# A change to a kernel

A Trainium2 kernel in raw Bass. Each change is traced through the code before it is run; then its result is given, and at the end why.

## The inputs

The reference program's inputs, by name, type and shape:

~~~text
x: float32 [8, 256, 512]
cond_2048: float32 [8, 512]
L0_cond_W_emb: float32 [512, 1024]
L0_cond_b_emb: float32 [1024]
L0_cond_g_norm: float32 [512]
L0_cond_W_qkv: float32 [512, 1536]
L0_cond_g_q: float32 [32]
L0_cond_g_k: float32 [32]
L0_cond_W_out: float32 [512, 512]
L1_cond_Wq: float32 [16, 256, 16]
L1_cond_Wk: float32 [16, 256, 16]
L1_cond_Wv: float32 [16, 256, 16]
L1_cond_Wo: float32 [256, 256]
~~~

## The kernel

This version passes the check below. Parts that the changes do not touch are left out, as marked.

~~~python
import concourse.bass as bass
from concourse import mybir
from contextlib import ExitStack
B, N, D, H, HD = 8, 256, 512, 16, 32
P = 128
NT = N // P
KC = D // P
G = 4
NG = H // G
NP = H // 2
S1, DK = 512, 16
ET, QT = N // P, S1 // P
SHIFT_ROW = 3 * HD
PAIR = 7 * HD
ODD = 3 * HD
EPS = 1e-6
NEG = 1e30
QKV_SLOTS = {0: 0, 1: 1, 2: 2, 3: 3, 4: 4, 5: 5}
STACK_SLOTS = {6: (0, 1), 7: (2, 3), 8: (4, 5), 9: (6, 7), 12: (8, 9), 13: (10, 11)}
STACK3_SLOTS = {0: (12, 13), 1: (14, 15)}
MAX_SLOTS = {8: (0, 1), 9: (2, 3), 10: (None, 4), 11: (5, 6), 12: (7,), 14: (8, 9), 15: (10, 11)}
MAX3_SLOTS = {2: (None, 12), 3: (13,), 4: (14,), 5: (15,)}
MAX_T_SLOTS = {6: 1, 14: 0}
XT_SLOTS = {10: 0, 11: 1}
WOUT_SLOTS = {6: 0, 7: 1}
PROJ1_SLOTS = {8: 0, 9: 1}
SCORE1_SLOTS = {10: 0, 11: 1, 12: 2, 13: 3}
E1T_SLOTS = {12: 0, 13: 1, 14: 2, 15: 3}
PV1_SLOTS = {13: 0, 14: 1, 15: 2}
NORM_SLOTS = {2: 0, 3: 1, 4: 2, 5: 3}
HI_SLOTS = {3: 0, 4: 1, 5: 2, 6: 3}
O_SPLIT_SLOTS = {8: 0, 9: 1, 13: 2}
PLACE_SLOT = 14
F32 = mybir.dt.float32
F32R = mybir.dt.float32r
ACT = mybir.ActivationFunctionType
ALU = mybir.AluOpType
AX = mybir.AxisListType
def at(batch, per_batch, more):
    return batch * per_batch + more
def wait(eng, sem, value):
    if not isinstance(value, int) or value > 0:
        eng.wait_ge(sem, value)
def maxima_of(slot, k, batch, slots):
    heads = slots.get(slot, ())[k:k + 1] if batch is not None else ()
    return [h for h in heads if h is not None]
def settle(eng, count, batch):
    if not isinstance(batch, int):
        eng.sem_inc(count, 1)
def f32(ap):
    return ap.bitcast(F32)
def build(nc, x, cond, W_emb, b_emb, g_norm, W_qkv, g_q, g_k, W_out, L1_Wq, L1_Wk, L1_Wv, L1_Wo, out):
    ctx = ExitStack()
    with ctx:
        def sb(name, shape, dt=F32, where=ctx):
            return where.enter_context(nc.sbuf_tensor(name, shape, dt))
        def sem(name):
            return ctx.enter_context(nc.semaphore(name))
# ... lines 59 to 93 left out
        x_in = sb("x_in", [P, NT, D])
# ... lines 95 to 111 left out
        x1 = sb("x1", [P, NT, D])
        mask_bc = sb("mask_bc", [P, S1])
# ... lines 114 to 117 left out
        kv1 = sb("kv1", [112, S1])
# ... lines 119 to 122 left out
        e1_hi = sb("e1_hi", [P, QT, P], F32R)
        e1_lo = sb("e1_lo", [P, QT, P], F32R)
        def bank(name):
            return ctx.enter_context(nc.psum_tensor(name, [P, 512], F32))
        ps_logit = [bank(f"ps_logit{k}") for k in range(2)]
        ps_max = [bank(f"ps_max{k}") for k in range(2)]
        ps_o = bank("ps_o")
        ps_a, ps_b, ps_c = bank("ps_a"), bank("ps_b"), bank("ps_c")
        s_cond, s_rows, s_wout, s_wo1, s_w1, s_gains = map(
            sem, ["s_cond", "s_rows", "s_wout", "s_wo1", "s_w1", "s_gains"])
        s_wemb = [sem(f"s_wemb{k}") for k in range(KC)]
        s_wqkv = [sem(f"s_wqkv{k}") for k in range(KC)]
        s_x, s_resid, s_mask, s_out = map(sem, ["s_x", "s_resid", "s_mask", "s_out"])
        s_shift = [sem(f"s_shift{k}") for k in range(2)]
        s_const, s_ident, s_condT, s_condT_sb, s_mod_ps, s_mod_b, s_mod, s_wsplit, s_w1sb, s_wo1sb, s_gain = map(
            sem, ["s_const", "s_ident", "s_condT", "s_condT_sb", "s_mod_ps", "s_mod_b", "s_mod", "s_wsplit",
                  "s_w1sb", "s_wo1sb", "s_gain"])
        s_mod_rows, s_modT = sem("s_mod_rows"), sem("s_modT")
        s_whi, s_ones, s_ones1, s_wdiag = sem("s_whi"), sem("s_ones"), sem("s_ones1"), sem("s_wdiag")
        p_xT, p_qkv, p_stack, p_max, p_maxT, p_logit, p_o, p_wout = map(
            sem, ["p_xT", "p_qkv", "p_stack", "p_max", "p_maxT", "p_logit", "p_o", "p_wout"])
        p_proj1, p_vT, p_score1, p_eT, p_o1, p_out1 = map(
            sem, ["p_proj1", "p_vT", "p_score1", "p_eT", "p_o1", "p_out1"])
        a_xms, a_xln, a_xy, a_xnT, a_raw, a_sq, a_ln, a_y, a_v, a_hi, a_stack, a_e, a_ohi = map(
            sem, ["a_xms", "a_xln", "a_xy", "a_xnT", "a_raw", "a_sq", "a_ln", "a_y", "a_v", "a_hi",
                  "a_stack", "a_e", "a_ohi"])
        a_oln, a_oy = map(sem, ["a_oln", "a_oy"])
        a_q1, a_vT, a_v1, a_e1, a_e1hi, a_sums = map(sem, ["a_q1", "a_vT", "a_v1", "a_e1", "a_e1hi", "a_sums"])
        v_ms, v_nt, v_y, v_qkn, v_stack, v_max, v_shift, v_oy, v_o, v_x1 = map(
            sem, ["v_ms", "v_nt", "v_y", "v_qkn", "v_stack", "v_max", "v_shift", "v_oy", "v_o",
                  "v_x1"])
        v_q1, v_k1, v_v1, v_score1, v_e1lo, v_head1, v_x2 = map(
            sem, ["v_q1", "v_k1", "v_v1", "v_score1", "v_e1lo", "v_head1", "v_x2"])
# ... lines 156 to 158 left out
        g_pad0, g_pad, g_k1hi, g_k1lo = map(sem, ["g_pad0", "g_pad", "g_k1hi", "g_k1lo"])
        passed_pool, passed_sp, passed_dve, passed_pe = map(
            sem, ["passed_pool", "passed_sp", "passed_dve", "passed_pe"])
        block = ctx.enter_context(nc.Block())
        def steps(eng, step):
            step(None, None, None, None, 0)
            step(None, None, None, 0, 1)
            step(None, None, 0, 1, 2)
            step(None, 0, 1, 2, 3)
            with eng.Fori(2, B - 2) as i:
                step(i - 2, i - 1, i, i + 1, i + 2)
            step(B - 4, B - 3, B - 2, B - 1, None)
            step(B - 3, B - 2, B - 1, None, None)
            step(B - 2, B - 1, None, None, None)
            step(B - 1, None, None, None, None)
        @block.sync
        def _(sp):
            sp.dma_start(cond_in[:], cond).then_inc(s_cond, 16)
            sp.dma_start(rows_in[0:8, :], b_emb.rearrange("(c p) -> c p", p=P)).then_inc(s_rows, 16)
            sp.dma_start(rows_in[8:12, :], g_norm.rearrange("(c p) -> c p", p=P)).then_inc(s_rows, 16)
            w_emb_v = W_emb.rearrange("(c p) n -> p c n", p=P)
            def load_x(n):
                if not isinstance(n, int) or n > 0:
                    sp.wait_ge(p_xT, at(n, 2, 0))
                settle(sp, passed_sp, n)
                sp.dma_start(x_in[:], x[n].rearrange("(t p) d -> p t d", p=P)).then_inc(s_x, 16)
            def load_weights():
                for c in range(KC):
                    sp.dma_start(w_emb_in[:, c], w_emb_v[:, c]).then_inc(s_wemb[c], 16)
                w_qkv_v = W_qkv.rearrange("(c p) n -> p c n", p=P)
                for c in range(KC):
                    sp.dma_start(w_qkv_in[:, c], w_qkv_v[:, c]).then_inc(s_wqkv[c], 16)
                sp.dma_start(gq_bc[:], g_q.partition_broadcast(P)).then_inc(s_gains, 16)
                sp.dma_start(gk_bc[:], g_k.partition_broadcast(P)).then_inc(s_gains, 16)
                sp.dma_start(w_out_in[:], W_out.rearrange("(c p) n -> p c n", p=P)).then_inc(s_wout, 16)
                for k in range(2):
                    sp.dma_start(wo1_in[k * DK:(k + 1) * DK],
                                 L1_Wo.rearrange("(j i) n -> i j n", i=DK)).then_inc(s_wo1, 16)
                for k, w in enumerate((L1_Wq, L1_Wk, L1_Wv)):
                    sp.dma_start(w1_in[:, k], w[1].rearrange("(e p) d -> p e d", p=P)).then_inc(s_w1, 16)
            def shift_rows(half, batch):
                wait(sp, v_shift, at(batch, 2, half + 1))
                settle(sp, passed_sp, batch)
                h0 = half * (H // 2)
                wait(sp, p_logit, at(batch, H, -(H // 2)) if half == 0 else at(batch, H, 0))
                settle(sp, passed_sp, batch)
                for t in range(NT):
                    sp.dma_start(
                        f32(q_stack[SHIFT_ROW:SHIFT_ROW + 1, h0:h0 + H // 2, t * P:(t + 1) * P]),
                        f32(shift_T[half][t * (H // 2):(t + 1) * (H // 2), :]),
                    ).then_inc(s_shift[half], 16)
            def step(r, l, b, f, n):
                if n is not None:
                    load_x(n)
                    if isinstance(n, int) and n == 0:
                        load_weights()
                if l is not None and isinstance(l, int) and l == 0:
                    sp.wait_ge(s_wsplit, KC + 1)
                    sp.wait_ge(s_wo1sb, 1)
                    sp.wait_ge(s_w1sb, 7)
                if l is not None:
                    wait(sp, v_head1, at(l, 12, 0))
                    settle(sp, passed_sp, l)
                    wait(sp, v_k1, at(l, 1, 0))
                    settle(sp, passed_sp, l)
                    wait(sp, g_pad, at(l, 1, 0))
                    settle(sp, passed_sp, l)
                    sp.dma_start(mask_bc[:], cond[l].partition_broadcast(P)).then_inc(s_mask, 16)
                if r is not None:
                    sp.wait_ge(v_x2, at(r, 2, 2))
                    settle(sp, passed_sp, r)
                    sp.dma_start(out[r].rearrange("(t p) d -> p t d", p=P), x1[:]).then_inc(s_out, 16)
                if l is not None:
                    wait(sp, s_out, at(l, 16, 0))
                    settle(sp, passed_sp, l)
                    sp.dma_start(x1[:], x[l].rearrange("(t p) d -> p t d", p=P)).then_inc(s_resid, 16)
                if b is not None:
                    shift_rows(1, b)
                if f is not None:
                    shift_rows(0, f)
            steps(sp, step)
            sp.wait_ge(s_out, 16 * B)
        @block.gpsimd
        def _(pool):
            g = nc.gpsimd
# ... lines 244 to 253 left out
            def copy(dst, src):
                return g.tensor_scalar(dst, src, 1.0, 0.0, ALU.mult, ALU.add)
            def gains():
                pool.wait_ge(s_gains, 32)
                g.tensor_tensor(gain_bc[:], gq_bc[:], gk_bc[:], ALU.mult).then_inc(s_gain, 1)
                pool.wait_ge(s_gain, 1)
                g.tensor_scalar(gain_bc[:], gain_bc[:], HD ** -0.5, 0.0, ALU.mult, ALU.add).then_inc(s_gain, 1)
                pool.wait_ge(s_gain, 2)
            def stack_ones():
                pool.wait_ge(s_mod_ps, 2 * KC)
                pool.wait_ge(s_wsplit, KC)
                g.memset(f32(k_stack[SHIFT_ROW:SHIFT_ROW + 1, :, :]), 1.0).then_inc(s_ones, 1)
                pool.wait_ge(s_ones, 1)
            def out_diagonal():
                pool.wait_ge(s_wout, 16)
                for c in range(KC):
                    block_c = w_out_in[:, c, c * P:(c + 1) * P]
                    g.tensor_tensor(block_c, block_c, ident, ALU.add).then_inc(s_wdiag, 1)
            def layer1_weights():
                pool.wait_ge(s_w1, 48)
                for k in range(3):
                    g.tensor_copy(wq1[:, :, 32 * k:32 * k + DK], w1_in[:, 0]).then_inc(s_w1sb, 1)
                    g.tensor_copy(wk1[:, :, 32 * k:32 * k + DK], w1_in[:, 1]).then_inc(s_w1sb, 1)
                g.tensor_copy(wq1[:, :, 96:96 + DK], w1_in[:, 2]).then_inc(s_w1sb, 1)
            def modulation(n):
                wait(pool, a_xnT, at(n, 4, 0))
                settle(pool, passed_pool, n)
                pool.wait_ge(s_mod, 2)
                g.tensor_copy(mod_cur[:], mod_all[:, n]).then_inc(g_mod, 1)
            def x_normalise(n):
                pool.wait_ge(a_xy, at(n, 1, 1))
                settle(pool, passed_pool, n)
                g.tensor_tensor(x_t[:], x_y[:], x_y[:], ALU.mult).then_inc(g_xn, 1)
                g.tensor_scalar(x_ms[:], x_ms[:], 1.0, EPS, ALU.mult, ALU.add).then_inc(g_xn, 1)
                pool.wait_ge(g_xn, at(n, 5, 2))
                g.tensor_tensor(x_t[:], x_ms[:], x_t[:], ALU.mult).then_inc(g_xn, 1)
                pool.wait_ge(g_xn, at(n, 5, 3))
                settle(pool, passed_pool, n)
                g.tensor_scalar(x_t[:], x_t[:], -0.5, 1.5, ALU.mult, ALU.add).then_inc(g_xn, 1)
                pool.wait_ge(g_xn, at(n, 5, 4))
                g.tensor_tensor(x_y[:], x_y[:], x_t[:], ALU.mult).then_inc(g_xn, 1)
                pool.wait_ge(g_xn, at(n, 5, 5))
                settle(pool, passed_pool, n)
                for t in range(NT):
                    g.tensor_scalar(x_in[:, t], x_in[:, t], x_y[:, t:t + 1], 0.0, ALU.mult, ALU.add).then_inc(g_x, 1)
            def x_split(n):
                pool.wait_ge(a_xnT, at(n, 4, 4))
# ... lines 301 to 307 left out
            def v_place(f, part):
                pool.wait_ge(a_v, at(f, 2, 2))
                settle(pool, passed_pool, f)
                wait(pool, p_o, at(f, H, -4) if part == 0 else at(f, H, 0))
                settle(pool, passed_pool, f)
                pairs = slice(0, 6) if part == 0 else slice(6, NP)
                for t in range(NT):
                    src = v_raw[:, t].rearrange("p (m k d) -> p m k d", k=2, d=HD)
                    for k in range(2):
                        ins = copy(v_pad[:, t, pairs, 4 * k * HD:(4 * k + 1) * HD], src[:, pairs, k])
                ins.then_inc(g_vpad, 1)
            def k_gain(f, t):
                pool.wait_ge(a_sq, at(f, 4, 2 * t + 2))
                k = qk_raw[:, t, 1].rearrange("p (h d) -> p h d", d=HD)
                gain = gain_bc[:].unsqueeze(1).to_broadcast([P, H, HD])
                g.tensor_tensor(k, k, gain, ALU.mult).then_inc(g_kgain, 1)
            def split(f, j):
                t, k = j // 2, j % 2
# ... lines 326 to 332 left out
            def o_lo_part(b, grp):
                pool.wait_ge(a_ohi, at(b, NG, grp + 1))
                g.tensor_tensor(o_lo[:, grp], o_n[grp % 2][:], f32(o_hi[:, grp]), ALU.subtract).then_inc(g_olo, 1)
            def mask_bias(l):
                pool.wait_ge(s_mask, at(l, 16, 16))
                settle(pool, passed_pool, l)
                wait(pool, v_score1, at(l, 4, 0))
                settle(pool, passed_pool, l)
                g.tensor_scalar(pad_bias[:], mask_bc[:], -1.0, 1.0, ALU.mult, ALU.add).then_inc(g_pad0, 1)
                pool.wait_ge(g_pad0, at(l, 1, 1))
                settle(pool, passed_pool, l)
                g.tensor_scalar(pad_bias[:], pad_bias[:], NEG, 0.0, ALU.mult, ALU.add).then_inc(g_pad, 1)
            def k1_split(l):
                pool.wait_ge(v_k1, at(l, 1, 1))
                settle(pool, passed_pool, l)
                copy(k1, kv1[0:96]).then_inc(g_k1hi, 1)
                pool.wait_ge(g_k1hi, at(l, 1, 1))
                g.tensor_tensor(k1[64:96], kv1[64:96], f32(k1[64:96]), ALU.subtract).then_inc(g_k1lo, 1)
                pool.wait_ge(g_k1lo, at(l, 1, 1))
            def step(r, l, b, f, n):
                if f is not None and isinstance(f, int) and f == 0:
                    gains()
                    stack_ones()
                if n is not None and isinstance(n, int) and n == 0:
                    x_normalise(n)
                    modulation(n)
                for s in range(H):
                    if b is not None and s == 0:
                        v_place(b, 1)
                    if l is not None and s == 1:
                        o_lo_part(l, NG - 1)
                    if f is not None and s in (1, 3):
                        k_gain(f, s // 2)
                    if f is not None and s in HI_SLOTS:
                        split(f, HI_SLOTS[s])
                    if l is not None and s == 4:
                        mask_bias(l)
                    if l is not None and s == 9:
                        k1_split(l)
                    if b is not None and s in O_SPLIT_SLOTS:
                        o_lo_part(b, O_SPLIT_SLOTS[s])
                    if n is not None and s == 8 and not (isinstance(n, int) and n == 0):
                        x_normalise(n)
                        modulation(n)
                    if n is not None and s == 12:
                        x_split(n)
                    if f is not None and s == PLACE_SLOT:
                        v_place(f, 0)
                if f is not None and isinstance(f, int) and f == 0:
                    out_diagonal()
                    layer1_weights()
            steps(pool, step)
        @block.scalar
        def _(act):
# ... lines 387 to 389 left out
            def weights_hi(c):
                act.wait_ge(s_wqkv[c], 16)
                a.activation(wqkv_hi[:, c], w_qkv_in[:, c], ACT.Copy).then_inc(s_whi, 1)
            def wout_hi_part():
                act.wait_ge(s_wdiag, KC)
                a.activation(wout_hi[:], w_out_in[:], ACT.Copy).then_inc(s_whi, 1)
            def x_squares(n, t):
                act.wait_ge(s_x, at(n, 16, 16))
                wait(act, g_x, at(n, 2, 0))
                wait(act, v_ms, at(n, 4, 0))
                a.activation(xn_T[:, 2 * t:2 * t + 2].rearrange("p c n -> p (c n)"), x_in[:, t], ACT.Square,
                             scale=D ** -0.5, accum_out=x_ms[:, t:t + 1]).then_inc(a_xms, 1)
            def x_rsqrt(n):
                act.wait_ge(a_xms, at(n, 2, 2))
                wait(act, g_x, at(n, 2, 0))
                a.activation(x_y[:], x_ms[:], ACT.Ln, bias=eps_col[:]).then_inc(a_xln, 1)
                act.wait_ge(a_xln, at(n, 1, 1))
                a.activation(x_y[:], x_y[:], ACT.Exp, scale=-0.5).then_inc(a_xy, 1)
            def modulate(n, j):
                act.wait_ge(g_mod, at(n, 1, 1))
                act.wait_ge(p_xT, at(n, 2, j + 1))
                for c in (2 * j, 2 * j + 1):
                    a.activation(xn_T[:, c], ps_a[:, (c % 2) * N:(c % 2 + 1) * N], ACT.Identity,
                                 scale=mod_cur[:, c:c + 1], bias=mod_cur[:, KC + c:KC + c + 1]).then_inc(a_xnT, 1)
            def qk_out(f, j):
                t, k = j // 2, j % 2
                act.wait_ge(p_qkv, at(f, 6, j + 1))
                wait(act, g_split, at(f, 8, 0))
                a.activation(qk_raw[:, t, k], ps_a[:], ACT.Copy).then_inc(a_raw, 1)
            def qk_square(f, j):
                t, k = j // 2, j % 2
                act.wait_ge(a_raw, at(f, 4, j + 1))
                if j < 2:
                    act.wait_ge(g_xlo, at(f, 1, 1))
                else:
                    act.wait_ge(v_ms, at(f, 4, j - 1))
                a.activation(squares[j % 2], qk_raw[:, t, k], ACT.Square, scale=HD ** -0.5).then_inc(a_sq, 1)
            def qk_rsqrt(f, j):
                act.wait_ge(v_ms, at(f, 4, j + 1))
                wait(act, v_qkn, at(f, 4, 0))
                a.activation(head_y[:, j], head_ms[:, j], ACT.Ln, bias=eps_col[:]).then_inc(a_ln, 1)
                act.wait_ge(a_ln, at(f, 4, j + 1))
                a.activation(head_y[:, j], head_y[:, j], ACT.Exp, scale=-0.5).then_inc(a_y, 1)
            def qk_hi(f, j):
                t, k = j // 2, j % 2
                act.wait_ge(v_qkn, at(f, 4, j + 1))
                wait(act, p_stack, at(f, 4 * NG, 0))
                a.activation(qk_split[:, k, t, :, 0:HD], qk_raw[:, t, k].rearrange("p (h d) -> p h d", d=HD),
                             ACT.Copy).then_inc(a_hi, 1)
            def v_out(f, t):
                act.wait_ge(p_qkv, at(f, 6, 5 + t))
                wait(act, g_vpad, at(f, 2, 0))
                a.activation(v_raw[:, t], ps_a[:], ACT.Copy).then_inc(a_v, 1)
            def stack_out(f, j, ps):
                grp, k, t = j // 4, j // 2 % 2, j % 2
                dst = (q_stack, k_stack)[k]
                act.wait_ge(p_stack, at(f, 4 * NG, j + 1))
                a.activation(dst[0:SHIFT_ROW, grp * G:(grp + 1) * G, t * P:(t + 1) * P],
                             ps[0:SHIFT_ROW, :].rearrange("p (h n) -> p h n", h=G), ACT.Copy).then_inc(a_stack, 1)
            def exp(b, h):
                act.wait_ge(p_logit, at(b, H, h + 1))
                wait(act, p_o, at(b, H, h - 1))
                a.activation(e[h % 2][:].rearrange("p t n -> p (t n)"), ps_logit[h % 2][:],
                             ACT.Exp).then_inc(a_e, 1)
            def o_reciprocal(b, pair):
                grp, k = pair // 2, pair % 2
                act.wait_ge(p_o, at(b, H, 2 * pair + 2))
                wait(act, g_olo, at(b, NG, grp - 1))
                o = o_n[grp % 2][k * 2 * HD:(k + 1) * 2 * HD, :]
                a.activation(o, ps_o[2 * HD:4 * HD, 0:N], ACT.Ln).then_inc(a_oln, 1)
                act.wait_ge(a_oln, at(b, NP, pair + 1))
                a.activation(o, o, ACT.Exp, scale=-1.0).then_inc(a_oy, 1)
            def o_hi_part(b, grp):
                act.wait_ge(v_o, at(b, NP, 2 * grp + 2))
                wait(act, p_wout, at(b, 2, 0))
                a.activation(o_hi[:, grp], o_n[grp % 2][:], ACT.Copy).then_inc(a_ohi, 1)
            def q1_out(l):
                act.wait_ge(p_proj1, at(l, 2, 1))
                wait(act, p_score1, at(l, 4, 0))
                a.activation(q1, ps_c[0:96, :], ACT.Copy, scale=-(DK ** -0.5)).then_inc(a_q1, 1)
                wait(act, p_vT, at(l, 1, 0))
                a.activation(kv1[96:112], ps_c[96:112, :], ACT.Copy).then_inc(a_vT, 1)
            def v1_hi(l):
                act.wait_ge(p_vT, at(l, 1, 1))
                wait(act, p_o1, at(l, 4, 0))
                a.activation(v1[:, :, 0:DK], ps_b[:, 0:QT * DK].rearrange("p (t d) -> p t d", d=DK),
                             ACT.Copy).then_inc(a_v1, 1)
            def exp1(l, q):
                act.wait_ge(v_score1, at(l, 4, q + 1))
                a.activation(e1[q % 2][:], e1[q % 2][:], ACT.Exp, scale=-1.0,
                             bias=min1[:, q:q + 1]).then_inc(a_e1, 1)
            def e1_hi_out(l, q):
                act.wait_ge(p_eT, at(l, 4, q + 1))
                wait(act, p_o1, at(l, 4, q))
                a.activation(e1_hi[:].rearrange("p t n -> p (t n)"), ps_b[:], ACT.Copy).then_inc(a_e1hi, 1)
            def sums1_out(l, q):
                act.wait_ge(p_o1, at(l, 4, q + 1))
                if q == 0:
                    act.wait_ge(g_k1lo, at(l, 1, 1))
                a.activation(sums1[:, q * P:(q + 1) * P], ps_c[0:4 * DK, 0:P], ACT.Copy).then_inc(a_sums, 1)
            def step(r, l, b, f, n):
                if n is not None and isinstance(n, int) and n == 0:
                    x_squares(n, 0)
                    x_squares(n, 1)
                    x_rsqrt(n)
                    weights_hi(0)
                    weights_hi(1)
                if f is not None and isinstance(f, int) and f == 0:
                    act.wait_ge(s_gain, 2)
                for s in range(H):
                    if b is not None:
                        exp(b, s)
                    if s == 0 and l is not None:
                        o_reciprocal(l, NP - 1)
                    if b is not None and s % 2 == 0 and s >= 2:
                        o_reciprocal(b, s // 2 - 1)
                    if r is not None and s == 0:
                        sums1_out(r, 3)
                    if l is not None and s in PV1_SLOTS:
                        sums1_out(l, PV1_SLOTS[s])
                    if f is not None and QKV_SLOTS.get(s, 9) < 4:
                        qk_out(f, QKV_SLOTS[s])
                    if f is not None and 4 <= QKV_SLOTS.get(s, 9) < 6:
                        v_out(f, QKV_SLOTS[s] - 4)
                    if b is not None and s in STACK3_SLOTS:
                        stack_out(b, STACK3_SLOTS[s][0], ps_b)
                    if f is not None and s in STACK_SLOTS:
                        stack_out(f, STACK_SLOTS[s][0], ps_a)
                    if l is not None:
                        if s == 8:
                            q1_out(l)
                        if s == 10:
                            v1_hi(l)
                        if s in E1T_SLOTS:
                            e1_hi_out(l, E1T_SLOTS[s])
                        if s - 1 in SCORE1_SLOTS:
                            exp1(l, SCORE1_SLOTS[s - 1])
                    if f is not None and s in NORM_SLOTS:
                        qk_rsqrt(f, NORM_SLOTS[s])
                    if f is not None and QKV_SLOTS.get(s, 9) < 4:
                        qk_square(f, QKV_SLOTS[s])
                    if l is not None and s == 1:
                        o_hi_part(l, NG - 1)
                    if f is not None and s in HI_SLOTS:
                        qk_hi(f, HI_SLOTS[s])
                    if b is not None and s in O_SPLIT_SLOTS:
                        o_hi_part(b, O_SPLIT_SLOTS[s])
                    if n is not None and not (isinstance(n, int) and n == 0):
                        if s in (5, 6):
                            x_squares(n, s - 5)
                        if s == 7:
                            x_rsqrt(n)
                    if n is not None and s in XT_SLOTS:
                        modulate(n, XT_SLOTS[s])
                if n is not None and isinstance(n, int) and n == 0:
                    weights_hi(2)
                    weights_hi(3)
                if f is not None and isinstance(f, int) and f == 0:
                    wout_hi_part()
            steps(act, step)
        @block.vector
        def _(dve):
# ... lines 552 to 556 left out
            def all_modulations():
                dve.wait_ge(s_condT_sb, 2)
                dve.wait_ge(s_mod_ps, 2 * KC)
                for half in range(2):
                    v.tensor_copy(mod_rows[:, half * D:(half + 1) * D],
                                  (ps_b, ps_c)[half][0:B, :]).then_inc(s_mod_rows, 1)
                dve.wait_ge(s_modT, 1)
                v.tensor_tensor(mod_all[:].rearrange("p b c -> p c b"),
                                ps_b[:, 0:2 * KC * B].rearrange("p (c b) -> p c b", b=B),
                                biasgain_T[:, 0:8].unsqueeze(2).to_broadcast([P, 8, B]), ALU.add).then_inc(s_mod_b, 1)
                dve.wait_ge(s_mod_b, 1)
                v.tensor_scalar(mod_all[:, :, 0:KC], mod_all[:, :, 0:KC], 1.0, None, ALU.add).then_inc(s_mod, 1)
                dve.wait_ge(s_mod, 1)
                v.tensor_tensor(mod_all[:, :, 0:KC], mod_all[:, :, 0:KC],
                                biasgain_T[:, 8:12].unsqueeze(1).to_broadcast([P, B, KC]), ALU.mult).then_inc(s_mod, 1)
            def weights_lo(c):
                dve.wait_ge(s_whi, c + 1)
                v.tensor_tensor(wqkv_lo[:, c], w_qkv_in[:, c], f32(wqkv_hi[:, c]), ALU.subtract).then_inc(s_wsplit, 1)
            def more_weights():
                dve.wait_ge(s_whi, KC + 1)
                v.tensor_tensor(wout_lo[:], w_out_in[:], f32(wout_hi[:]), ALU.subtract).then_inc(s_wsplit, 1)
                dve.wait_ge(s_wo1, 32)
                v.tensor_reduce(wo1, wo1_in[:].rearrange("i j n -> i n j"), AX.X, ALU.add).then_inc(s_wo1sb, 1)
                dve.wait_ge(s_wsplit, KC + 1)
                dve.wait_ge(s_wo1sb, 1)
                dve.wait_ge(s_w1sb, 7)
                v.memset(f32(v1[:, :, 2 * DK:]), 1.0).then_inc(s_ones1, 1)
            def newton(y, ms, t, count, seen):
                v.tensor_tensor(t, y, y, ALU.mult).then_inc(count, 1)
                dve.wait_ge(count, seen(1))
                v.scalar_tensor_tensor(out=t, in0=ms, scalar=EPS, in1=t, op0=ALU.add, op1=ALU.mult).then_inc(count, 1)
                dve.wait_ge(count, seen(2))
                v.tensor_scalar(t, t, -0.5, 1.5, ALU.mult, ALU.add).then_inc(count, 1)
                dve.wait_ge(count, seen(3))
                return v.tensor_tensor(y, y, t, ALU.mult)
            def mean_squares(f, j):
                dve.wait_ge(a_sq, at(f, 4, j + 1))
                v.tensor_reduce(head_ms[:, j], squares[j % 2].rearrange("p (h d) -> p h d", d=HD),
                                AX.X, ALU.add).then_inc(v_ms, 1)
            def qk_norm(f, j):
                t, k = j // 2, j % 2
# ... lines 598 to 604 left out
                v.tensor_tensor(val, val, head_y[:, j].unsqueeze(2).to_broadcast([P, H, HD]),
                                ALU.mult).then_inc(v_qkn, 1)
            def stack_out(f, j, ps):
                grp, k, t = j // 4, j // 2 % 2, j % 2
                dst = (q_stack, k_stack)[k]
                dve.wait_ge(p_stack, at(f, 4 * NG, j + 1))
                v.tensor_copy(dst[0:SHIFT_ROW, grp * G:(grp + 1) * G, t * P:(t + 1) * P],
                              ps[0:SHIFT_ROW, :].rearrange("p (h n) -> p h n", h=G)).then_inc(v_stack, 1)
            def row_max(b, h):
                dve.wait_ge(p_max, at(b, H, h + 1))
                v.tensor_reduce(maxima[:, h // 8, :, h % 8], ps_max[h % 2][:].rearrange("p (t n) -> p t n", t=NT),
                                AX.X, ALU.max).then_inc(v_max, 1)
            def shift_out(batch, half):
                dve.wait_ge(p_maxT, at(batch, 2, half + 1))
                wait(dve, s_shift[half], at(batch, 32, 0))
                v.tensor_scalar(shift_T[half][:], (ps_a, ps_b)[half][0:H, 0:P], -1.0, None, ALU.mult).then_inc(v_shift, 1)
            def o_norm(b, pair):
                grp, k = pair // 2, pair % 2
                dve.wait_ge(a_oy, at(b, NP, pair + 1))
                o = o_n[grp % 2][k * 2 * HD:(k + 1) * 2 * HD, :]
                sums, dens = ps_o[0:2 * HD, 0:N], ps_o[2 * HD:4 * HD, 0:N]
                v.scalar_tensor_tensor(out=dens, in0=dens, scalar=-1.0, in1=o, op0=ALU.mult,
                                       op1=ALU.mult).then_inc(v_oy, 1)
                v.tensor_tensor(o, sums, o, ALU.mult).then_inc(v_oy, 1)
                dve.wait_ge(v_oy, at(b, 2 * NP, 2 * pair + 2))
                v.scalar_tensor_tensor(out=o, in0=dens, scalar=2.0, in1=o, op0=ALU.add,
                                       op1=ALU.mult).then_inc(v_o, 1)
            def x1_out(l, t):
                dve.wait_ge(p_wout, at(l, 2, t + 1))
                dve.wait_ge(s_resid, at(l, 16, 16))
                v.tensor_tensor(x1[:, t], ps_c[:], x1[:, t], ALU.add).then_inc(v_x1, 1)
            def q1_lo(l):
                dve.wait_ge(a_q1, at(l, 1, 1))
                dve.wait_ge(a_vT, at(l, 1, 1))
                v.scalar_tensor_tensor(out=q1[32:64], in0=ps_c[32:64, :], scalar=-(DK ** -0.5),
                                       in1=f32(q1[32:64]), op0=ALU.mult, op1=ALU.subtract).then_inc(v_q1, 1)
            def k1_mask(l):
                dve.wait_ge(p_proj1, at(l, 2, 2))
                dve.wait_ge(s_mask, at(l, 16, 16))
                wait(dve, v_head1, at(l, 12, 0))
                v.tensor_tensor(kv1[0:96], ps_b[0:96, :], mask_bc[0:96, :], ALU.mult).then_inc(v_k1, 1)
            def v1_lo(l):
                dve.wait_ge(a_v1, at(l, 1, 1))
                v.tensor_tensor(v1[:, :, DK:2 * DK], ps_b[:, 0:QT * DK].rearrange("p (t d) -> p t d", d=DK),
                                f32(v1[:, :, 0:DK]), ALU.subtract).then_inc(v_v1, 1)
            def score1(l, q):
                dve.wait_ge(p_score1, at(l, 4, q + 1))
                dve.wait_ge(g_pad, at(l, 1, 1))
                wait(dve, p_eT, at(l, 4, q - 1) if q >= 2 else at(l, 4, 0))
                settle(dve, passed_dve, l)
                v.tensor_tensor_reduce(out=e1[q % 2][:], in0=ps_c[:], in1=pad_bias[:], scale=1.0, scalar=3e38,
                                       op0=ALU.add, op1=ALU.min, accum_out=min1[:, q:q + 1]).then_inc(v_score1, 1)
            def e1_lo_out(l, q):
                dve.wait_ge(a_e1hi, at(l, 4, q + 1))
                v.tensor_tensor(e1_lo[:].rearrange("p t n -> p (t n)"), ps_b[:],
                                f32(e1_hi[:]).rearrange("p t n -> p (t n)"), ALU.subtract).then_inc(v_e1lo, 1)
            def head1_out(l, q):
                cols = slice(q * P, (q + 1) * P)
                dve.wait_ge(a_sums, at(l, 4, q + 1))
                wait(dve, p_out1, at(l, 2, 0))
                v.reciprocal(head1_T[:, cols], sums1[2 * DK:4 * DK, cols]).then_inc(v_head1, 1)
                dve.wait_ge(v_head1, at(l, 12, 3 * q + 1))
                v.tensor_tensor(head1_T[:, cols], head1_T[:, cols], sums1[0:2 * DK, cols], ALU.mult).then_inc(v_head1, 1)
                dve.wait_ge(v_head1, at(l, 12, 3 * q + 2))
                v.tensor_tensor(head1_T[:, cols], head1_T[:, cols], mask_bc[0:2 * DK, cols],
                                ALU.mult).then_inc(v_head1, 1)
            def x2_out(r, t):
                dve.wait_ge(p_out1, at(r, 2, t + 1))
                v.tensor_tensor(x1[:, t], (ps_b, ps_c)[t][:], x1[:, t], ALU.add).then_inc(v_x2, 1)
            def step(r, l, b, f, n):
                if n is not None and isinstance(n, int) and n == 0:
                    all_modulations()
                    weights_lo(0)
                    weights_lo(1)
                    weights_lo(2)
                    weights_lo(3)
                for s in range(H):
                    for h in maxima_of(s, 0, b, MAX3_SLOTS):
                        row_max(b, h)
                    for h in maxima_of(s, 0, f, MAX_SLOTS):
                        row_max(f, h)
                    if s == 6 and b is not None:
                        shift_out(b, 1)
                    if l is not None and s == 0:
                        o_norm(l, NP - 1)
                    if b is not None and s % 2 == 0 and s >= 2:
                        o_norm(b, s // 2 - 1)
                    if r is not None and s == 2:
                        head1_out(r, 3)
                    if f is not None and s in NORM_SLOTS:
                        qk_norm(f, NORM_SLOTS[s])
                    if f is not None and QKV_SLOTS.get(s, 9) < 4:
                        mean_squares(f, QKV_SLOTS[s])
                    if l is not None and s in WOUT_SLOTS:
                        x1_out(l, WOUT_SLOTS[s])
                    if r is not None and s == 3:
                        x2_out(r, 0)
                        x2_out(r, 1)
                    if l is not None:
                        if s == 9:
                            k1_mask(l)
                        if s == 10:
                            v1_lo(l)
                        if s in E1T_SLOTS:
                            e1_lo_out(l, E1T_SLOTS[s])
                    if s == 14 and f is not None:
                        shift_out(f, 0)
                    for h in maxima_of(s, 1, b, MAX3_SLOTS):
                        row_max(b, h)
                    for h in maxima_of(s, 1, f, MAX_SLOTS):
                        row_max(f, h)
                    if l is not None and s in SCORE1_SLOTS:
                        score1(l, SCORE1_SLOTS[s])
                    if l is not None and s in (14, 15):
                        head1_out(l, s - 14)
                    if b is not None and s in STACK3_SLOTS:
                        stack_out(b, STACK3_SLOTS[s][1], ps_c)
                    if f is not None and s in STACK_SLOTS:
                        stack_out(f, STACK_SLOTS[s][1], ps_b if s < 12 else ps_a)
                    if l is not None and s == 8:
                        q1_lo(l)
                    if r is not None and s == 0:
                        head1_out(r, 2)
                if f is not None and isinstance(f, int) and f == 0:
                    more_weights()
            steps(dve, step)
        @block.tensor
        def _(pe):
            mm, tr = nc.tensor.matmul, nc.tensor.transpose
            pe.wait_ge(s_ident, 1)
            pe.wait_ge(s_cond, 16)
            pe.wait_ge(s_rows, 32)
# ... lines 737 to 739 left out
            def modulation_product():
# ... lines 741 to 747 left out
                for m in range(2 * KC):
                    ins = tr(ps_b[:, m * B:(m + 1) * B], mod_rows[:, m * P:(m + 1) * P], ident[0:B, 0:B])
                ins.then_inc(s_modT, 1)
            def product3(ps, a_hi_, a_lo_, w_hi_, w_lo_, toks, cols, part):
                todo = [(a, w, c) for c in range(KC) for a, w in ((a_hi_, w_hi_), (a_lo_, w_hi_), (a_hi_, w_lo_))]
                half = len(todo) // 2
                for n in range(part * half, (part + 1) * half):
                    a, w, c = todo[n]
                    ins = mm(ps[:], a[:, c, toks], w[:, c, cols], start=(n == 0), stop=(n == len(todo) - 1))
                return ins
            freed = {"a": (s_condT_sb, 2), "b": (s_mod_b, 1), "c": (s_mod_rows, 2)}
            def use(name, reader, value):
                if freed[name] is not None:
                    wait(pe, *freed[name])
                freed[name] = (reader, value)
                return {"a": ps_a, "b": ps_b, "c": ps_c}[name]
            def x_T(n, j):
                ps = use("a", a_xnT, at(n, 4, 2 * j + 2))
                pe.wait_ge(g_x, at(n, 2, 2))
                for c in range(2):
                    for t in range(NT):
                        ins = tr(ps[:, c * N + t * P:c * N + (t + 1) * P],
                                 x_in[:, t, (2 * j + c) * P:(2 * j + c + 1) * P], ident)
                ins.then_inc(p_xT, 1)
            def qkv_product(f, j, part):
                t = j // 2 if j < 4 else j - 4
# ... lines 774 to 779 left out
                if part == 1:
                    ins.then_inc(p_qkv, 1)
            def out_product(l, t, part):
                if part == 0:
                    use("c", v_x1, at(l, 2, t + 1))
                    pe.wait_ge(g_olo, at(l, NG, NG))
                ins = product3(ps_c, o_hi, o_lo, wout_hi, wout_lo, slice(t * P, (t + 1) * P), slice(0, D), part)
                if part == 1:
                    ins.then_inc(p_wout, 1)
            def stack(f, j):
                grp, k, t = j // 4, j // 2 % 2, j % 2
# ... lines 791 to 793 left out
                for h in range(G):
                    ins = tr(ps[0:SHIFT_ROW, h * P:(h + 1) * P].bitcast(F32R), qk_split[:, k, t, grp * G + h, :],
                             ident_r[:])
                ins.then_inc(p_stack, 1)
            def max_logits(b, h):
                wait(pe, v_max, at(b, H, h - 1))
                pe.wait_ge(a_stack, at(b, 8, 2 * (h // G + 1)))
                pe.wait_ge(v_stack, at(b, 8, 2 * (h // G + 1)))
                for t in range(NT):
                    ins = mm(ps_max[h % 2][:, t * N:(t + 1) * N], q_stack[0:SHIFT_ROW, h, t * P:(t + 1) * P],
                             k_stack[0:SHIFT_ROW, h, :], start=True, stop=True)
                ins.then_inc(p_max, 1)
            def max_T(batch, half):
                ps = use("ab"[half], v_shift, at(batch, 2, half + 1))
                pe.wait_ge(v_max, at(batch, H, (half + 1) * (H // 2)))
                tr(ps[0:H, 0:P], maxima[:, half].rearrange("p t h -> p (t h)"), ident).then_inc(p_maxT, 1)
            def logits(b, h):
                wait(pe, a_e, at(b, H, h - 1))
                pe.wait_ge(s_shift[h // 8], at(b, 32, 32))
                for t in range(NT):
                    ins = mm(ps_logit[h % 2][:, t * N:(t + 1) * N], k_stack[:, h, t * P:(t + 1) * P],
                             q_stack[:, h, :], start=True, stop=True)
                ins.then_inc(p_logit, 1)
            def weighted_v(b, h):
                pair, odd = h // 2, h % 2
                if odd == 0:
                    wait(pe, v_o, at(b, NP, pair))
                pe.wait_ge(a_e, at(b, H, h + 1))
                pe.wait_ge(g_vpad, at(b, 2, 1 if pair < 6 else 2))
                for t in range(NT):
                    lhsT = v_pad[:, t, pair, odd * ODD:odd * ODD + P]
                    ins = mm(ps_o[:, 0:N], lhsT, e[h % 2][:, t, :],
                             start=(odd == 0 and t == 0), stop=(odd == 1 and t == NT - 1))
                ins.then_inc(p_o, 1)
            def project1(l, k):
                w, m = ((wq1, 112), (wk1, 96))[k]
                ps = use("cb"[k], (v_q1, v_k1)[k], at(l, 1, 1))
                pe.wait_ge(v_x1, at(l, 2, 2))
                for t in range(ET):
                    ins = mm(ps[0:m, :], w[:, t, :], x1[:, t, :], start=(t == 0), stop=(t == ET - 1))
                ins.then_inc(p_proj1, 1)
            def v1_T(l):
                ps = use("b", v_v1, at(l, 1, 1))
                pe.wait_ge(a_vT, at(l, 1, 1))
                settle(pe, passed_pe, l)
                for t in range(QT):
                    ins = tr(ps[:, t * DK:(t + 1) * DK], kv1[96:112, t * P:(t + 1) * P], ident[96:112, 96:112])
                ins.then_inc(p_vT, 1)
            def scores1(l, q):
                ps = use("c", v_score1, at(l, 4, q + 1))
                pe.wait_ge(v_q1, at(l, 1, 1))
                pe.wait_ge(g_k1lo, at(l, 1, 1))
                mm(ps[:], q1[:, q * P:(q + 1) * P], k1, start=True, stop=True).then_inc(p_score1, 1)
            def e1_transposes(l, q):
                ps = use("b", v_e1lo, at(l, 4, q + 1))
                pe.wait_ge(a_e1, at(l, 4, q + 1))
                for t in range(QT):
                    ins = tr(ps[:, t * P:(t + 1) * P], e1[q % 2][:, t * P:(t + 1) * P], ident)
                ins.then_inc(p_eT, 1)
            def weighted_v1(l, q):
                ps = use("c", a_sums, at(l, 4, q + 1))
                pe.wait_ge(v_e1lo, at(l, 4, q + 1))
                pe.wait_ge(v_v1, at(l, 1, 1))
                for t in range(QT):
                    mm(ps[:, 0:P], v1[:, t, :], e1_hi[:, t, :], start=(t == 0), stop=False)
                    ins = mm(ps[:, 0:P], v1[:, t, :], e1_lo[:, t, :], start=False, stop=(t == QT - 1))
                ins.then_inc(p_o1, 1)
            def out1(r, t):
                ps = use("bc"[t], v_x2, at(r, 2, t + 1))
                pe.wait_ge(v_head1, at(r, 12, 12))
                mm(ps[:], wo1[:, t * P:(t + 1) * P], head1_T, start=True, stop=True).then_inc(p_out1, 1)
            def step(r, l, b, f, n):
                if n is not None and isinstance(n, int) and n == 0:
# ... lines 867 to 881 left out
                for s in range(H):
                    def products(part):
                        if f is not None and s in QKV_SLOTS:
                            qkv_product(f, QKV_SLOTS[s], part)
                        if l is not None and s in WOUT_SLOTS:
                            out_product(l, WOUT_SLOTS[s], part)
                    def stacks(k):
                        if b is not None and s in STACK3_SLOTS:
                            stack(b, STACK3_SLOTS[s][k])
                        if f is not None and s in STACK_SLOTS:
                            stack(f, STACK_SLOTS[s][k])
                    def maxima_products(k):
                        for h in maxima_of(s, k, b, MAX3_SLOTS):
                            max_logits(b, h)
                        for h in maxima_of(s, k, f, MAX_SLOTS):
                            max_logits(f, h)
# ... lines 898 to 917 left out
                    if l is not None and s == 10:
                        v1_T(l)
                    if l is not None and s in E1T_SLOTS:
                        e1_transposes(l, E1T_SLOTS[s])
                    if r is not None and s == 3:
                        out1(r, 0)
                        out1(r, 1)
                    maxima_products(1)
                    if l is not None:
                        if s in SCORE1_SLOTS:
                            scores1(l, SCORE1_SLOTS[s])
                    stacks(1)
                    if n is not None and s in XT_SLOTS:
                        x_T(n, XT_SLOTS[s])
            steps(pe, step)
_INS = ['x', 'cond_2048', 'L0_cond_W_emb', 'L0_cond_b_emb', 'L0_cond_g_norm', 'L0_cond_W_qkv', 'L0_cond_g_q',
        'L0_cond_g_k', 'L0_cond_W_out', 'L1_cond_Wq', 'L1_cond_Wk', 'L1_cond_Wv', 'L1_cond_Wo']
_OUT = ((B, N, D), 'float32')
def kernel(**inputs):
    import numpy as _np
    import concourse.bacc as _bacc
    from concourse import mybir as _mybir
    from concourse.bass_utils import run_bass_kernel_spmd as _run
    nc = _bacc.Bacc("TRN2", target_bir_lowering=False, num_devices=1)
    arrays, args = {}, []
    for name in _INS:
        a = _np.ascontiguousarray(inputs[name])
        arrays[f"in_{name}_dram"] = a
        args.append(nc.dram_tensor(f"in_{name}_dram", a.shape, _mybir.dt.from_np(a.dtype), kind="ExternalInput").ap())
    shape, dtype = _OUT
    args.append(nc.dram_tensor("out_0_dram", shape, _mybir.dt.from_np(_np.dtype(dtype)), kind="ExternalOutput").ap())
# ... lines 949 to 952 left out
~~~

## The check

Each version is built for the chip and then run in the instruction-level simulator with its race detector on. The run must end, and the outputs must be finite and agree with the reference within bounds. A version can fail by a data race, a semaphore race, a deadlock, NaN or inf, wrong values, a read of memory that it has not written, or a refusal by the build. The simulator fills memory that was never written with NaN and refuses most reads of bytes that still belong to an earlier tile.

## Change 1, to the kernel above

~~~diff
--- before.py
+++ after.py
@@ -171,6 +171,8 @@
             step(B - 3, B - 2, B - 1, None, None)
             step(B - 2, B - 1, None, None, None)
             step(B - 1, None, None, None, None)
+        def residual(batch):
+            return x_in if isinstance(batch, int) and batch == B - 1 else x1
         @block.sync
         def _(sp):
             sp.dma_start(cond_in[:], cond).then_inc(s_cond, 16)
@@ -212,6 +214,9 @@
                     load_x(n)
                     if isinstance(n, int) and n == 0:
                         load_weights()
+                if l is not None and isinstance(l, int) and l == B - 1:
+                    sp.wait_ge(p_xT, 2 * B)
+                    sp.dma_start(residual(l)[:], x[l].rearrange("(t p) d -> p t d", p=P)).then_inc(s_resid, 16)
                 if l is not None and isinstance(l, int) and l == 0:
                     sp.wait_ge(s_wsplit, KC + 1)
                     sp.wait_ge(s_wo1sb, 1)
@@ -227,8 +232,8 @@
                 if r is not None:
                     sp.wait_ge(v_x2, at(r, 2, 2))
                     settle(sp, passed_sp, r)
-                    sp.dma_start(out[r].rearrange("(t p) d -> p t d", p=P), x1[:]).then_inc(s_out, 16)
-                if l is not None:
+                    sp.dma_start(out[r].rearrange("(t p) d -> p t d", p=P), residual(r)[:]).then_inc(s_out, 16)
+                if l is not None and not (isinstance(l, int) and l == B - 1):
                     wait(sp, s_out, at(l, 16, 0))
                     settle(sp, passed_sp, l)
                     sp.dma_start(x1[:], x[l].rearrange("(t p) d -> p t d", p=P)).then_inc(s_resid, 16)
@@ -632,7 +637,7 @@
             def x1_out(l, t):
                 dve.wait_ge(p_wout, at(l, 2, t + 1))
                 dve.wait_ge(s_resid, at(l, 16, 16))
-                v.tensor_tensor(x1[:, t], ps_c[:], x1[:, t], ALU.add).then_inc(v_x1, 1)
+                v.tensor_tensor(residual(l)[:, t], ps_c[:], residual(l)[:, t], ALU.add).then_inc(v_x1, 1)
             def q1_lo(l):
                 dve.wait_ge(a_q1, at(l, 1, 1))
                 dve.wait_ge(a_vT, at(l, 1, 1))
@@ -670,7 +675,7 @@
                                 ALU.mult).then_inc(v_head1, 1)
             def x2_out(r, t):
                 dve.wait_ge(p_out1, at(r, 2, t + 1))
-                v.tensor_tensor(x1[:, t], (ps_b, ps_c)[t][:], x1[:, t], ALU.add).then_inc(v_x2, 1)
+                v.tensor_tensor(residual(r)[:, t], (ps_b, ps_c)[t][:], residual(r)[:, t], ALU.add).then_inc(v_x2, 1)
             def step(r, l, b, f, n):
                 if n is not None and isinstance(n, int) and n == 0:
                     all_modulations()
@@ -830,7 +835,7 @@
                 ps = use("cb"[k], (v_q1, v_k1)[k], at(l, 1, 1))
                 pe.wait_ge(v_x1, at(l, 2, 2))
                 for t in range(ET):
-                    ins = mm(ps[0:m, :], w[:, t, :], x1[:, t, :], start=(t == 0), stop=(t == ET - 1))
+                    ins = mm(ps[0:m, :], w[:, t, :], residual(l)[:, t, :], start=(t == 0), stop=(t == ET - 1))
                 ins.then_inc(p_proj1, 1)
             def v1_T(l):
                 ps = use("b", v_v1, at(l, 1, 1))
~~~

### Trace

1. The diff in order.
- New helper `residual(batch)`: gives `x_in` for the Python int B-1 = 7 and `x1` for everything else, loop registers included.
- SP, early in `step`: for l = 7 it waits `p_xT` >= 16, then loads `x[7]` into `x_in` with `s_resid` +16.
- SP, store: the source becomes `residual(r)`, still on `s_out`.
- SP, old residual load: skipped for l = 7, together with its `s_out` wait of 112.
- DVE `x1_out` and `x2_out`: read and write `residual(...)`; the PSUM operands `ps_c`, `ps_b` are unchanged.
- PE `project1`: the moving operand becomes `residual(l)`.

2. Which batches take which buffer? `eng.Fori(2, B - 2)` runs i = 2..5, so n reaches 7, l reaches 4 and r reaches 3 as registers, all resolving to `x1`. The tail calls are step(4,5,6,7,None), step(5,6,7,None,None), step(6,7,None,None,None) and step(7,None,None,None,None). Integer 7 arrives as l in the third and as r in the fourth. DVE, PE and SP call the same helper, so batch 7 uses `x_in` consistently and batches 0..6 use `x1`.

3. Operand legality: `x_in = sb("x_in", [P, NT, D])` and `x1 = sb("x1", [P, NT, D])` have the same shape and the F32 default. `x_in[:, t, :]` is 512 fp32 columns in SBUF, as `x1[:, t, :]` was. The vector operations keep one PSUM input and one SBUF input. No space is added.

4. Can the early load overwrite `x_in` while it is still needed for n = 7? `x_T(n, j)` increments `p_xT` twice per batch, so 16 means both transposes of batch 7 completed. Each waits `pe.wait_ge(g_x, at(n, 2, 2))` = 16, so Pool's in-place scaling has finished. That scaling follows `a_xy` = 8, which follows `a_xln`, which follows `a_xms` = 16, so both ScalarE `x_squares` reads are done too. `x_split`'s body is partly left out; its printed wait is on `a_xnT`, and no read of `x_in` is printed there. The printed accesses are closed by `sp.wait_ge(p_xT, 2 * B)`.

5. Who uses `x_in` afterwards? DVE `x1_out(7, t)` waits `s_resid` >= 16*7+16 = 128. If every one of the eight loads has landed, the count is 128, and no ninth load exists, so 128 cannot be met early. `project1(7)` waits `v_x1` >= 16. The store waits `v_x2` >= 16. That path is ordered.

6. The removed `s_out` wait: it protected `x1` from being reloaded before store 6 finished. Batch 7 no longer writes `x1`, so that hazard goes away. Stores 6 and 7 may now share `s_out` in flight, but the last partial wait on `s_out` is at(6,16,0) = 96, issued before store 6. Only `sp.wait_ge(s_out, 16 * B)` = 128 remains, which needs every store.

7. The removed wait also had a second effect: did it order consecutive increments of `s_resid`? In the old order, residual load l came after `s_out` >= 16*l. Store l-1 follows `v_x2` >= 2(l-1)+2, and `x2_out(l-1)` comes after `x1_out(l-1)` on DVE, whose wait `dve.wait_ge(s_resid, at(l, 16, 16))` had by then passed. So load l-1 had landed and its waiter was through before load l could increment. At most one residual load was in flight.

8. The same question for the new pair, loads 6 and 7. Load 6 is issued in step(5,6,7,None,None), into `x1`, raising `s_resid` from 96 to 112. After it on SP in that step comes `shift_rows(1, 7)`: `wait(sp, v_shift, 16)`, then `p_logit` >= 112, then two row DMAs on `s_shift[1]`. With f None the step ends. In step(6,7,None,None,None) n is None, so the next thing is `sp.wait_ge(p_xT, 2 * B)` and load 7 with `s_resid` +16. No wait on `s_resid` stands between them, nor on `v_x1`.

9. Does one of those waits imply it indirectly?
- `p_xT` = 16 comes from n = 7 transposes, made in the loop's last trip (i = 5), two SP steps before load 6's step is over. It says nothing about load 6.
- `p_logit` = 112 is the end of batch 6's logits; `logits` waits on `a_e` and `s_shift`, not on the residual.
- `v_shift` = 16 comes from DVE `shift_out(7, 1)`. In DVE's step the code `if s == 6 and b is not None: shift_out(b, 1)` stands above `if l is not None and s in WOUT_SLOTS: x1_out(l, ...)`, and `WOUT_SLOTS = {6: 0, 7: 1}`. So within the same slot 6 the shift is issued before `x1_out(6, 0)`. The increment to 16 therefore does not show that the `s_resid` >= 112 wait has passed.
The `s_out`, `v_x2`, `v_head1`, `v_k1` and `g_pad` waits in SP's l = 7 step all come after load 7 and so do not hold it back. PE's call order is partly left out, but whatever slot `max_T(7, 1)` has, DVE's own order already puts `shift_out(7, 1)` ahead of `x1_out(6, 0)`.

10. Does issue order on SP's queue close it? The Trainium skill's DMA page on bandwidth and descriptors says completion is not FIFO for an issuing engine, and that two DMAs in flight on one semaphore can let a wait for the earlier one pass on the later one's engine completions. Concretely: `s_resid` stands at 96 with load 6 outstanding; load 7's contribution can supply part of the 16 needed for 112. Then `x1_out(6, 0)` reads `x1[:, 0]` before load 6 has landed, and also writes it beside that DMA. So the wait for 112 can be met by two different increments. Of the other shared counters, `s_rows` 32, `s_gains` 32 and `s_shift` 32 per batch are waited on as whole totals, so the same pattern is harmless there.

11. Could it hang? Load 7 waits only for `p_xT`, which reaches 16 from work independent of it. `x1_out(7)` gets its 128, and the stores and the last wait of 128 are reachable. No cycle appears.

12. Weighing: buffer selection, `x_in` reuse and the store path close. The one fault is the unordered pair of `s_resid` increments: load 7 moved ahead of every wait that proved load 6 consumed. The absence of ordering is in the program on every schedule, so a race detector should meet it at the wait for 112 even when the transfers land in order. The unsafe access to `x1` is its consequence and ranks second, as a data race. The forecast is a semaphore race.

Verdict before the run: it fails with a semaphore race (chance of passing: 7 in 100).

### Result

The version failed with a semaphore race.

~~~text
SemaphoreRace: DVE (I-3136) waits for semaphore $115 s_resid >= 112, which can be met by SP (I-207) (incremented it to 112) and also by SP (I-213) (incremented it to 128): on hardware the wait may pass after either.
~~~

## Trying a fix

Steps 8 to 10 found this fault: I-207 is load 6 (112), I-213 is load 7 (128), and DVE I-3136 is the `x1_out` wait of batch 6. Load 7 must follow both `x1_out(6, t)` waits, which `v_x1` >= 14 proves while the early position stays.

~~~diff
--- before.py
+++ after.py
@@ -217,4 +217,5 @@
                 if l is not None and isinstance(l, int) and l == B - 1:
                     sp.wait_ge(p_xT, 2 * B)
+                    sp.wait_ge(v_x1, at(l, 2, 0))
                     sp.dma_start(residual(l)[:], x[l].rearrange("(t p) d -> p t d", p=P)).then_inc(s_resid, 16)
                 if l is not None and isinstance(l, int) and l == 0:
~~~

Both DVE waits for 112 precede the increment of `v_x1` to 14, so load 7 now comes after them. No deadlock should follow: the later `v_x2` >= 14 wait on SP already implies this one, and load 6 is issued before it. The increment of `v_x1` to 15 needs load 7. The load still precedes store 6, with `x_in` as its buffer. The remaining risk is a hidden access to `x_in` in the left-out lines. Chance of passing: 91 in 100.

The patched version passed the check.

The run confirms that the reported race is gone and that no fault hid behind it; it says nothing of a chip, where the patched version was not run. The patch cures the fault but adds more order than needed. "Load 7 must follow both" is too strong: an SP wait for load 6 to land would also do. Load 7 can no longer overlap `x1_out(6, 0)` or `x1_out(6, 1)`; it already stood behind the `v_shift` and `p_logit` waits of `shift_rows(1, 7)`. The code shows no further place to mend.

## Why change 1 failed

The deciding rule is that an increment which a wait does not count is safe when it is ordered after the wait, or after the increments that the wait counted. Load 7 was ordered after neither. The Trainium skill's DMA page gives the hardware side: a wait can pass on a later DMA's engine completions. In the kernel before the change, `wait(sp, s_out, at(l, 16, 0))` kept load 7 behind store 6, hence behind `x1_out(6, t)`. A chip could add `ps_c` to `x1` before `x[6]` has landed (not run).

The trace in hindsight. One detail is false: step 9 lists an `s_out` wait in SP's l = 7 step, but the change skips that wait for l = 7, as step 1 says; nothing rests on it. Steps 8, 9 and 10 decided the case, and their counts hold when recounted. The failing run confirms the wait and both increments. It does not settle step 11's absence of a hang for the failing version; the patched version did end. Step 4 leaves `x_split`'s body open and step 9 the order of PE calls; neither carries the finding. The unsafe access to `x1`, ranked second, follows from the same pair: in the patched version load 7 cannot supply any part of the count for load 6.

To carry over. When a DMA is moved earlier to a new buffer but keeps its old counting semaphore, check whether any wait before it still proves that the previous DMA on that semaphore landed or that its waiter passed. The removed buffer-reuse wait may have been the only such proof.
